# A change to a kernel

A Trainium2 kernel in raw Bass for eight cores. Each change is traced through the code before it is run; then its result is given, and at the end why.

## The inputs

From the reference program:

~~~python
kernel_name = 'mk_seq_preln_d1_jaxref_1024_db268a'
def setup_inputs(seed: int = 0):
    np.random.seed(seed)
    _w = jnp.asarray
    def _L0_attn_setup():
        import jax, jax.numpy as jnp
        import numpy as np
        NUM_HEADS = 1
        LN_EPS = 1e-05
        key = jax.random.key(seed)
        ks = jax.random.split(key, 4)
        B, L, D = (8, 4096, 1024)
        x = jax.random.normal(ks[0], (B, L, D), dtype=jnp.float32)
        qkv_w = jax.random.normal(ks[1], (3 * D, D), dtype=jnp.float32) * np.float32(np.sqrt(1.0 / D))
        qkv_b = jnp.zeros((3 * D,), dtype=jnp.float32)
        proj_w = jax.random.normal(ks[2], (D, D), dtype=jnp.float32) * np.float32(np.sqrt(1.0 / D))
        proj_b = jnp.zeros((D,), dtype=jnp.float32)
        return {'x': x, 'norm_w': jnp.ones((D,), dtype=jnp.float32), 'norm_b': jnp.zeros((D,), dtype=jnp.float32), 'qkv_w': qkv_w, 'qkv_b': qkv_b, 'proj_w': proj_w, 'proj_b': proj_b}
    _L0_attn_in = _L0_attn_setup()
    def _L0_ffn_setup():
        import jax, jax.numpy as jnp
        import numpy as np
        MANT_BITS = 8
        _PWL_X = jnp.linspace(-4.0, 4.0, 33, dtype=jnp.float32)
        _PWL_Y = 0.5 * _PWL_X * (1.0 + jax.lax.erf(_PWL_X / jnp.sqrt(jnp.float32(2.0))))
        def float2fix(x, mantissa_bits):
            s = jnp.float32(2.0 ** mantissa_bits)
            q = jnp.round(x * s) / s
            return x + jax.lax.stop_gradient(q - x)
        def pwlin_gelu_basic(x, mantissa_bits_in, mantissa_bits_out):
            xq = float2fix(x, mantissa_bits_in)
            y = jnp.interp(xq, _PWL_X, _PWL_Y)
            y = jnp.where(xq > 4.0, xq, jnp.where(xq < -4.0, jnp.float32(0.0), y))
            return float2fix(y, mantissa_bits_out)
        key = jax.random.key(seed)
        k_x, k_w1, k_b1, k_w2, k_b2 = jax.random.split(key, 5)
        dim, ff_dim = (1024, 4096)
        B, S = (32, 512)
        sc1 = 1.0 / np.sqrt(dim)
        sc2 = 1.0 / np.sqrt(ff_dim)
        return {'x': jax.random.normal(k_x, (B, S, dim), dtype=jnp.float32), 'w1': jax.random.uniform(k_w1, (dim, ff_dim), jnp.float32, -sc1, sc1), 'b1': jax.random.uniform(k_b1, (ff_dim,), jnp.float32, -sc1, sc1), 'w2': jax.random.uniform(k_w2, (ff_dim, dim), jnp.float32, -sc2, sc2), 'b2': jax.random.uniform(k_b2, (dim,), jnp.float32, -sc2, sc2)}
    _L0_ffn_in = _L0_ffn_setup()
    _d = {
        "L0_attn_x": _L0_attn_in["x"],
        "L0_attn_norm_w": _L0_attn_in["norm_w"],
        "L0_attn_norm_b": _L0_attn_in["norm_b"],
        "L0_attn_qkv_w": _L0_attn_in["qkv_w"],
        "L0_attn_qkv_b": _L0_attn_in["qkv_b"],
        "L0_attn_proj_w": _L0_attn_in["proj_w"],
        "L0_attn_proj_b": _L0_attn_in["proj_b"],
        "L0_ffn_w1": _L0_ffn_in["w1"],
        "L0_ffn_b1": _L0_ffn_in["b1"],
        "L0_ffn_w2": _L0_ffn_in["w2"],
        "L0_ffn_b2": _L0_ffn_in["b2"],
    }
    _x0 = _d["L0_attn_x"]
    _d["L0_attn_x"] = jax.random.normal(jax.random.fold_in(jax.random.key(seed), 1), (16, 2048, 1024), dtype=_x0.dtype)
    del _x0
    return _d
~~~

## The kernel

This version passes the check below. Parts that the changes do not touch are left out, as marked.

~~~python
import contextlib
import numpy as np
import ml_dtypes
import concourse.bass as bass
import concourse.mybir as mybir
from concourse.bass_utils import run_bass_kernel_spmd
F32 = mybir.dt.float32
BF16 = mybir.dt.bfloat16
I32 = mybir.dt.int32
AF = mybir.ActivationFunctionType
ALU = mybir.AluOpType
AX = mybir.AxisListType
T = 4096
TB = 2048
NB = 16
D = 1024
FF = 4096
NF = 32
LAG = 5
LAG0 = 8
N_TOKENS = [[24], [25, 26], [27], [28, 29], [30], [31], [], [], []]
NX = 4
NE = 5
RB_SLOT = [8, 4]
WQ_SLOTS = [10, 11, 12, 13]
HALF_SLOTS = [g for g in range(2, 16) if g not in WQ_SLOTS]
N_HALVES = len(HALF_SLOTS)
SCALE = float(np.float32(1.0) / np.float32(np.sqrt(np.float32(2048.0))))
EPS = 1e-5
BASE = 1152
CAP = 229344
OFF_Z = BASE
OFF_WQ = OFF_Z + 32768
OFF_WK = OFF_WQ + 16384
OFF_P = OFF_WK + 16384
OFF_GW = OFF_P + 16384
OFF_WV = OFF_GW + 16384
OFF_TM = OFF_WV + 16384
OFF_ZT = OFF_TM + 16384
OFF_N = OFF_ZT + 32768
OFF_EZ = OFF_N + 16384
OFF_RING = OFF_EZ + 4096
OFF_RB = OFF_RING + 6 * 4096
OFF_NW = OFF_RB + 4096
OFF_ROWS = OFF_NW + 4096
OFF_BVR = OFF_ROWS + 4096
OFF_SMALL = OFF_BVR + 2048
DTB = {F32: 4, BF16: 2, I32: 4}
LO = [0, 1, 2, 3]
HI = [4, 5, 6, 7]
XB = [LO, HI]
YB = [HI, LO]
G_GROUPS = [(0, 512, 1024, 0, 0), (1, 640, 1024, 1, 0), (7, 896, 1024, 1, 384), (2, 768, 1024, 2, 0),
            (6, 768, 1024, 2, 256), (3, 896, 1024, 3, 0), (5, 640, 1024, 3, 128), (3, 384, 896, 4, 0),
            (2, 256, 768, 5, 0), (4, 512, 1024, 6, 0), (1, 128, 640, 7, 0), (0, 0, 512, 8, 0)]
G_BANK = [[0, 1, 2, 3, 6, 5, 7, 4, 0], [2, 3, 1, 2, 3, 0, 1, 2, 3]]
G_ORDER = [0, 1, 2, 3, 4, 5, 6, 9, 7, 8, 10, 11]
G_SLOTS = [[0], [1, 2], [3, 4], [5, 6], [7], [8], [9], [10], [11]]
OUT0_SLOTS = {0: [0, 1], 1: [2], 2: [3], 3: [4], 4: [5], 6: [6], 7: [7], 8: [8]}
TR_PLACE = {7: (1, 0), 6: (2, 0), 5: (3, 0), 4: (0, 0), 3: (0, 512), 2: (3, 640), 1: (2, 768)}
RING_UNITS = ([("T", 0, k) for k in range(8)] + [("X", 1, t) for t in range(16)]
# ... lines 62 to 65 left out
UNIT = {unit: u for u, unit in enumerate(RING_UNITS)}
def score_pair(b, qt):
    return (XB[b] if qt % 4 < 2 else YB[b])[2 * (qt % 2)]
def n_bank(b, s):
    return [4, 5, 6, 7, 2, 3][s % 6] if b == 1 else s % 8
def n_slot(b, i):
    if b == 1:
        return i if i < 4 else i + 1
    return i if i < 8 else i + 2
def n_tile_of(b, s):
    return s if s < RB_SLOT[b] else s - 2 + b
def h_bank(n):
    if n < NE:
        return n % 2
    return 4 + (n % 4 if n < 32 else 2 * (n % 2))
def build_program():
    nc = bass.Bass("TRN2", target_bir_lowering=False, dynamic_dma_scratch_size=1024)
    def din(name, shape, dtype=F32):
        return nc.dram_tensor(name, shape, dtype, kind="ExternalInput").ap()
# ... lines 85 to 101 left out
    ys = nc.dram_tensor("ys", [T, D], F32, kind="ExternalOutput").ap()
    mscr = nc.dram_tensor("mscr", [2, TB], F32, kind="Internal").ap()
    rbscr = nc.dram_tensor("rbscr", [2, D], F32, kind="Internal").ap()
    z2scr = nc.dram_tensor("z2scr", [T, D], BF16, kind="Internal").ap()
    x1scr = nc.dram_tensor("x1scr", [T, D], F32, kind="Internal").ap()
    with contextlib.ExitStack() as stack:
        E = stack.enter_context
        def sb(name, shape, dtype, off):
            need = DTB[dtype]
            for s_ in shape[1:]:
                need *= s_
            assert off + need <= CAP, (name, off, need)
            return nc.alloc_sbuf_tensor_at(name, list(shape), dtype, offset=off)
        Z = sb("Z", [128, 16, 1024], BF16, OFF_Z)
# ... lines 116 to 122 left out
        mm_ = sb("mm_", [128, 8, 1024], BF16, OFF_TM)
        xo = [sb(f"xo{i}", [128, 1024], F32, OFF_TM + 4096 * i) for i in range(4)]
        zt = sb("zt", [128, 8, 2048], BF16, OFF_ZT)
        nn = sb("nn", [128, 8, 1024], BF16, OFF_N)
# ... lines 127 to 134 left out
        xin = [sb(f"xin{i}", [128, 1024], F32, xin_off[i]) for i in range(16)]
        rbb = sb("rbb", [128, 1024], F32, OFF_RB)
        b2b = sb("b2b", [128, 1024], F32, OFF_RB)
        nwb = sb("nwb", [128, 1024], F32, OFF_NW)
# ... lines 139 to 161 left out
        def kb_of(n):
            return kbe[n % 2] if n < NE else kb[(n - NE) % 3]
        def ga_of(n):
            return gae[n % 2] if n < NE else ga[(n - NE) % 3]
        def gb_of(n):
            return gbe[n % 2] if n < NE else gb[(n - NE) % 3]
        def rbits_of(n):
            return rbe[n % 2] if n < NE else rbits[(n - NE) % 5]
        small_next = [OFF_SMALL]
        def small(name, shape, dtype=F32):
            need = DTB[dtype]
            for s_ in shape[1:]:
                need *= s_
            off = small_next[0]
            small_next[0] = off + (need + 31) // 32 * 32
            return sb(name, shape, dtype, off)
# ... lines 178 to 186 left out
        mv = small("mv", [128, 32, 2])
        sd = small("sd", [128, 32])
        sr = small("sr", [128, 32])
        nms = small("nms", [128, 32])
        sdx = small("sdx", [128, 32])
        sx = small("sx", [128, 32])
        A1 = small("A1", [128, 32])
        A2 = small("A2", [128, 32])
        mv2 = small("mv2", [128, 32, 2])
        sd2 = small("sd2", [128, 32])
        sr2 = small("sr2", [128, 32])
        nms2 = small("nms2", [128, 32])
        mx = small("mx", [128, 16])
        mxb = small("mxb", [128, 16])
        su = small("su", [128, 16])
        rc = small("rc", [128, 16])
        sc = small("sc", [128, 8])
        colq = small("colq", [128, 8, 2], BF16)
        colk = small("colk", [128, 8, 2], BF16)
        bvn = small("bvn", [128, 8])
        bvs = small("bvs", [128, 8])
        ceps = small("ceps", [128, 1])
        ceps2 = small("ceps2", [128, 1])
        c025 = small("c025", [128, 1])
        ones = small("ones", [128, 1])
        warm = small("warm", [128, 1])
        pf = E(nc.psum_tensor("pf", [128, 4096], F32))
        def bank(i, n=512, off=0):
            return pf[:, 512 * i + off:512 * i + off + n]
        def bank16(i):
            return pf[:, 512 * i:512 * (i + 1)].bitcast(BF16)
        names = ["d_const", "d_nwb", "d_nbb", "d_rows", "d_pb", "d_rbst", "d_rbb", "d_b2", "d_ms", "d_half", "d_ye", "d_half1",
                 "pe_g", "pe_mt", "pe_tr", "pe_t1", "pe_sum", "pe_mv", "pe_s", "pe_m", "pe_n", "pe_rb", "pe_out",
                 "pe_h", "pe_y", "pe_o", "pe_z",
                 "v_set", "v_z", "v_mt", "v_bn", "v_st", "v_sr", "v_nms", "v_ap", "v_a12", "v_g", "v_t1", "v_sc", "v_col", "v_rows",
                 "v_max", "v_mb", "v_bv", "v_bvs", "v_bvr", "v_rc", "v_m", "v_n", "v_rb",
                 "v_acc", "v_x1", "v_bn2", "v_st2", "v_sr2", "v_bits", "v_ar", "v_d", "v_mul", "v_h", "v_u", "v_o",
                 "a_sd", "a_z", "a_sdx", "a_tr", "a_t1", "a_exp", "a_w", "a_m", "a_n", "a_tl", "a_sd2",
                 "a_z2", "a_k", "a_g", "a_i",
                 "g_acc", "g_ms", "g_nms", "g_nms2", "g_zt", "g_rb", "g_d", "g_b2"]
        S = {n: E(nc.semaphore(n)) for n in names}
        d_ring = [E(nc.semaphore(f"d_ring{i}")) for i in range(6)]
        d_x1st = [E(nc.semaphore(f"d_x1st{i}")) for i in range(4)]
        d_z2st = [E(nc.semaphore(f"d_z2st{i}")) for i in range(2)]
        d_z2cm = [E(nc.semaphore(f"d_z2cm{i}")) for i in range(2)]
        d_xh = [E(nc.semaphore(f"d_xh{i}")) for i in range(NX)]
        d_out = [E(nc.semaphore(f"d_out{i}")) for i in range(NX)]
        d_xin = [E(nc.semaphore(f"d_xin{i}")) for i in range(16)]
        d_mrow = [E(nc.semaphore(f"d_mrow{i}")) for i in range(4)]
        d_wq = [E(nc.semaphore(f"d_wq{i}")) for i in range(4)]
        d_wk = [E(nc.semaphore(f"d_wk{i}")) for i in range(2)]
        d_wv = [E(nc.semaphore(f"d_wv{i}")) for i in range(2)]
        d_p = [E(nc.semaphore(f"d_p{i}")) for i in range(2)]
        d_w1 = [E(nc.semaphore(f"d_w1{i}")) for i in range(8)]
        d_w2b = d_w1
        d_w2a = [E(nc.semaphore(f"d_w2a{i}")) for i in range(8)]
        def landed(eng, u):
            eng.wait_ge(d_ring[u % 6], 16 * (u // 6 + 1))
        def sync_program(s):
            def wait_slot(u):
                kind, b, i = RING_UNITS[u - 6]
                if kind == "T":
                    s.wait_ge(S["g_zt"], 16 * b + i + 1)
                elif kind == "X":
                    s.wait_ge(S["a_z"], 16 + i + 1)
                else:
                    s.wait_ge(S["a_tl"], 16 * b + i + 1)
            def load(u):
                if u >= 6:
                    wait_slot(u)
                kind, b, i = RING_UNITS[u]
                if kind == "T":
                    src = xt_h[b][128 * (i % 8):128 * (i % 8 + 1), 1024 * (i // 8):1024 * (i // 8 + 1)]
                else:
                    src = x_tile(16 * b + i)
                s.dma_start(out=ring[u % 6][:], in_=src).then_inc(d_ring[u % 6], 16)
            def store_means(b):
                s.wait_ge(S["v_mt"], b + 1)
                s.dma_start(out=mscr[b].rearrange("(t p) -> t p", p=128), in_=mt[:]).then_inc(S["d_ms"], 16)
            def load_mean_row(b, h):
                s.wait_ge(S["d_ms"], 16 * (b + 1))
                s.dma_start(out=mrow[2 * b + h][:],
                            in_=mscr[b, 1024 * h:1024 * (h + 1)].partition_broadcast(128)
                            ).then_inc(d_mrow[2 * b + h], 16)
            def load_bias_rows():
                s.dma_start(out=bqk[0:2, :], in_=bq2_h).then_inc(S["d_rows"], 16)
                s.dma_start(out=bqk[32:34, :], in_=bk2_h).then_inc(S["d_rows"], 16)
            def load_z2cm(c, js=range(8)):
                for j in js:
                    s.dma_start(out=z2cm[c % 2][:, j, :],
                                in_=z2scr[512 * c:512 * (c + 1), 128 * j:128 * (j + 1)],
                                transpose=True).then_inc(d_z2cm[c % 2], 16)
            def x_tile(g):
                return xs[128 * g:128 * (g + 1), :]
# ... lines 281 to 292 left out
            store_means(0)
            s.dma_start(out=rbb[:, 256:512], in_=pbg_h).then_inc(S["d_pb"], 16)
            load_mean_row(0, 0)
            for u in range(UNIT["X", 1, 6]):
                load(u)
            s.wait_ge(S["pe_s"], 8)
            load_mean_row(0, 1)
            for u in range(UNIT["X", 1, 6], UNIT["T", 0, 8] + 6):
                load(u)
            def store_z2(g):
                s.wait_ge(S["a_z2"], g + 1)
                s.dma_start(out=z2scr[128 * g:128 * (g + 1), :], in_=z2b[g % 2][:]).then_inc(d_z2st[g % 2], 16)
            def out_stores(b):
                u = UNIT["T", 0, 8] + 6 if b == 0 else UNIT["O", 1, 6]
                for m in range(16):
                    g = 16 * b + m
                    last = min(UNIT["O", b, min(m + 1, 15)] + 6, UNIT["O", b, 15])
                    while u <= last:
                        load(u)
                        u += 1
                    if b == 0 and m == 8:
                        store_means(1)
                    if b == 1 and m == 11:
                        s.wait_ge(S["pe_out"], 24)
                        s.wait_ge(S["a_i"], NE)
                        s.dma_start(out=yt[:, 0:NE, 0, :, :].rearrange("p r t k -> p r (t k)"), in_=ye[:]
                                    ).then_inc(S["d_ye"], 16)
                    s.wait_ge(S["v_x1"], g + 1)
                    s.dma_start(out=x1scr[128 * g:128 * (g + 1), :], in_=xo[g % 4][:]).then_inc(d_x1st[g % 4], 16)
                    if m >= 1:
                        store_z2(g - 1)
                store_z2(16 * b + 15)
            out_stores(0)
            s.wait_ge(S["pe_out"], 16)
            load_bias_rows()
            s.wait_ge(S["v_g"], 24)
            load_mean_row(1, 0)
            for u in range(UNIT["T", 1, 0], UNIT["T", 1, 6]):
                load(u)
            load_mean_row(1, 1)
            s.wait_ge(S["g_rb"], 16)
            s.wait_ge(S["v_x1"], 16)
            s.dma_start(out=rbb[:, 256:512], in_=pbg_h).then_inc(S["d_pb"], 16)
            for u in range(UNIT["T", 1, 6], UNIT["O", 1, 0]):
                load(u)
            s.wait_ge(S["g_zt"], 24)
            s.wait_ge(d_z2st[0], 128)
            s.wait_ge(d_z2st[1], 128)
            load_z2cm(0, range(4))
            s.wait_ge(S["pe_s"], 16)
            load_z2cm(0, range(4, 8))
            for u in range(UNIT["O", 1, 0], UNIT["O", 1, 6]):
                load(u)
            out_stores(1)
            s.wait_ge(S["g_rb"], 32)
            s.dma_start(out=b2b[:], in_=b2b_h).then_inc(S["d_b2"], 16)
            s.wait_ge(S["a_tl"], 32)
            for i in range(4):
                s.wait_ge(d_x1st[i], 128)
            for i in range(2):
                s.wait_ge(d_z2st[i], 256)
            def half_tile(ap, c, k):
                r = 128 * (4 * c + k % 4)
                return ap[r:r + 128, 512 * (k // 4):512 * (k // 4 + 1)]
            def load_half(n):
                if n >= NX:
                    s.wait_ge(d_out[n % NX], 16 * (n // NX))
                s.dma_start(out=xh[n % NX][:], in_=half_tile(x1scr, n // 8, n % 8)).then_inc(d_xh[n % NX], 16)
            load_z2cm(1)
            for n in range(NX - 1):
                load_half(n)
            for n in range(64):
                c, k = n // 8, n % 8
                if k == 0 and c < 6:
                    s.wait_ge(S["pe_h"], 32 * (c + 1))
                    load_z2cm(c + 2)
                if n + NX - 1 < 64:
                    load_half(n + NX - 1)
                if n < 63:
                    s.wait_ge(S["v_o"], n + 1)
                    s.dma_start(out=half_tile(ys, c, k), in_=xh[n % NX][:]).then_inc(d_out[n % NX], 16)
            for p in range(2):
                s.wait_ge(S["v_o"], 64 + p)
                s.dma_start(out=half_tile(ys, 7, 7)[:, 256 * p:256 * (p + 1)],
                            in_=xh[63 % NX][:, 256 * p:256 * (p + 1)]).then_inc(d_out[63 % NX], 16)
            for i in range(NX):
                s.wait_ge(d_out[i], 16 * len(range(i, 64, NX)) + (16 if i == 63 % NX else 0))
        def tensor_program(t):
            def g_mm(b, idx, tile, start, stop):
                row, c0, c1, gb_, off = G_GROUPS[idx]
                first = off == 0
                return t.matmul(bank(G_BANK[b][gb_], c1 - c0, off), Z[:, tile, 128 * row:128 * (row + 1)],
                                Z[:, tile, c0:c1], start=start, stop=stop, skip_group_check=not first)
            def transposes(b, j):
                if j == 7 or b == 1:
                    t.wait_ge(S["d_const"], 48)
                bk, off = TR_PLACE[j]
                out = bank16(bk)
                for i in range(j):
                    mm = t.transpose(out[:, off + 128 * i:off + 128 * (i + 1)], gm[:, i, 128 * j:128 * (j + 1)],
                                     ident[:])
                mm.then_inc(S["pe_tr"], 1)
            def col_sums(b, bk):
                if b == 0:
                    t.wait_ge(S["v_acc"], 3)
                else:
                    t.wait_ge(S["g_acc"], N_HALVES + 22)
                for j in range(8):
                    mm = t.matmul(bank(bk, 1, j), acc[:, 128 * j:128 * (j + 1)], ones[:], start=True, stop=True)
                mm.then_inc(S["pe_sum"], 1)
            def mean_rows(b):
                t.wait_ge(S["g_ms"], 5 * (b + 1))
                for i in range(3):
                    mm = t.matmul(pf[0:16, 256:384], mpart[:, i, :], ident[:], start=(i == 0), stop=(i == 2),
                                  skip_group_check=True)
                mm.then_inc(S["pe_mt"], 1)
# ... lines 409 to 447 left out
            def score_biases(b, qt):
                pair = score_pair(b, qt)
                first = qt % 4 >= 2
                if qt in (6, 7):
                    t.wait_ge(S["a_exp"], 8 * b + qt - 3)
                for h in range(2):
                    mm = t.matmul(bank(pair + h), rq[32 * h:32 * h + 2, 128 * qt:128 * (qt + 1)],
                                  rk[32 * h:32 * h + 2, 512 * h:512 * (h + 1)], start=first, stop=not first)
                if not first:
                    mm.then_inc(S["pe_s"], 1)
# ... lines 458 to 471 left out
            def wait_m(b, i):
                t.wait_ge(S["v_m"] if i % 2 else S["a_m"], 8 * b + i // 2 + 1)
# ... lines 474 to 493 left out
            def wait_n_slot(b, s):
                if s == RB_SLOT[b]:
                    t.wait_ge(S["v_rb"], b + 1)
                else:
                    j = n_tile_of(b, s)
                    t.wait_ge(S["v_n"] if j % 2 else S["a_n"], 8 * b + j // 2 + 1)
            def w1_col(ft, j):
                o = 512 * (j % 2) + 128 * (ft % 4)
                return slice(o, o + 128)
            def ffn1(c, ft):
                n = 32 * c + ft
                if n >= 33:
                    t.wait_ge(S["a_k"], n - 1 if n >= 34 else 31)
                elif n >= NE + 4:
                    t.wait_ge(S["a_k"], n - 3)
                elif 2 <= n < NE:
                    t.wait_ge(S["a_k"], n - 1)
                if c == 0 and ft % 4 == 0:
                    t.wait_ge(d_w1[ft // 4], 32)
# ... lines 513 to 545 left out
            def n_stage_0():
                n_first(0)
                for s in range(4, 18):
                    if s == 9:
                        continue
                    if s >= 8:
                        wait_n_slot(0, 1 if s == 17 else s - 8)
                    n_tile(0, s)
            def n_stage_1():
                n_first(1)
                t.wait_ge(d_z2cm[0], 128)
                ffn1(0, 0)
                for s in range(4, 17):
                    if s >= 6:
                        wait_n_slot(1, s - 6)
                    n_tile(1, s)
                    if s % 2 == 1 and s < 13:
                        ffn1(0, (s - 3) // 2)
            def out_tile(b, m):
# ... lines 565 to 568 left out
                if m % 8 == 0:
                    t.wait_ge(S["g_zt"], g + 8)
                for d in range(8):
                    if b == 1 and m == 0 and d == 0:
                        t.wait_ge(S["a_k"], NE)
                    if m == 0:
                        t.wait_ge(S["a_n"], 8 * b + max(d + 1, 6))
# ... lines 576 to 663 left out
            def y_tile(c, ft, tt):
                q, r = ft // 8, ft % 8
                return yt[:, r, q, tt, :] if c % 2 == 0 else yt[:, r, tt, q, :]
            def first_half(c, ft):
                t.wait_ge(S["a_i"], 32 * c + ft + 1)
                if c == 0 and ft == 0:
                    t.wait_ge(S["d_ye"], 16)
# ... lines 671 to 680 left out
            def last_quarter(r, p):
                if r == 0 and p == 0:
                    t.wait_ge(S["v_u"], 62)
                for q in range(4):
                    mm = t.matmul(bank([7, 4][p], 256), y_tile(7, 8 * q + r, 3),
                                  w2[1][:, 4 * r + q, 256 * p:256 * (p + 1)],
                                  start=(r == 0 and q == 0), stop=(r == 7 and q == 3))
                if r == 7:
                    mm.then_inc(S["pe_z"], 1)
            def second_half(c, tt, r):
                if r == 0:
# ... lines 692 to 695 left out
                    else:
                        t.wait_ge(S["a_k"], 30 + 2 * tt)
                if c == 0 and tt == 0:
                    t.wait_ge(d_w2b[r], 48)
                if tt == 0:
                    t.wait_ge(S["a_i"], 32 * c + 24 + r + 1)
                for q in range(4):
                    mm = t.matmul(bank(HALF1_BANKS[tt % 2]), y_tile(c, 8 * q + r, tt), w2[1][:, 4 * r + q, :],
# ... lines 704 to 742 left out
        def vector_program(v):
# ... lines 744 to 764 left out
            def finish_stats(g):
                v.wait_ge(S["a_sd"], g + 1)
                v.reciprocal(out=sr[:, g:g + 1], in_=sd[:, g:g + 1]).then_inc(S["v_sr"], 1)
                if 1 <= g < 16:
                    return
                v.wait_ge(S["v_sr"], g + 1)
                v.tensor_scalar(out=nms[:, g:g + 1], in0=mv[:, g, 0:1], scalar1=sr[:, g:g + 1], scalar2=-1.0,
                                op0=ALU.mult, op1=ALU.mult).then_inc(S["v_nms"], 1)
            def accumulate_last(k):
                if k == 12:
                    v.wait_ge(S["g_acc"], N_HALVES + 7)
                    v.wait_ge(S["a_z"], 16)
                else:
                    v.wait_ge(S["v_acc"], k - 12)
                v.tensor_tensor(out=acc[:], in0=acc[:], in1=Z[:, k + 1, :], op=ALU.add).then_inc(S["v_acc"], 1)
            def mean_evict(b):
                v.wait_ge(S["pe_mt"], b + 1)
                if b == 1:
                    v.wait_ge(S["d_ms"], 16)
                v.tensor_copy(out=mt[:], in_=pf[0:16, 256:384]).then_inc(S["v_mt"], 1)
            def residual_scales(b):
                o = slice(16 * b, 16 * (b + 1))
                v.wait_ge(S["a_sdx"], b + 1)
                v.reciprocal(out=sx[:, o], in_=sdx[:, o]).then_inc(S["v_ap"], 1)
                v.wait_ge(S["v_ap"], b + 1)
                v.tensor_scalar(out=A1[:, o], in0=sx[:, o], scalar1=1.0, scalar2=None, op0=ALU.add)
                v.scalar_tensor_tensor(out=A2[:, o], in0=mv[:, o, 0], scalar=-1.0, in1=sx[:, o],
                                       op0=ALU.mult, op1=ALU.mult).then_inc(S["v_a12"], 1)
            def gram_evict(b, idx):
                row, c0, c1, gb_, off = G_GROUPS[idx]
                v.scalar_tensor_tensor(out=gm[:, row, c0:c1], in0=bank(G_BANK[b][gb_], c1 - c0, off),
                                       scalar=nwc[:, row:row + 1], in1=nwb[:, c0:c1],
                                       op0=ALU.mult, op1=ALU.mult).then_inc(S["v_g"], 1)
            def t1_evict(b, i):
                h, d = i // 8, 7 - i % 8 if b == 0 else i % 8
                if b == 1 and h == 0:
                    v.wait_ge(d_x1st[d // 2], 64)
                    v.wait_ge(S["a_z2"], 12 + d // 2 + 1)
                v.wait_ge(S["pe_t1"], 16 * b + i + 1)
                v.tensor_copy(out=t1m[:, d, 512 * h:512 * (h + 1)],
                              in_=bank(YB[b][3 - i % 4])).then_inc(S["v_t1"], 1)
            def columns(b, bk):
# ... lines 807 to 816 left out
                v.scalar_tensor_tensor(out=colq[:, :, 0], in0=nbc, scalar=2048.0, in1=sc[:],
                                       op0=ALU.mult, op1=ALU.add).then_inc(S["v_col"], 1)
            def query_row(b, h, p):
                o = 512 * YB[b][3]
                v.scalar_tensor_tensor(out=rq[p:p + 2, 512 * h:512 * (h + 1)], in0=bqk[0:2, 512 * h:512 * (h + 1)],
                                       scalar=c2[:], in1=pf[32 * h:32 * h + 2, o:o + 512], op0=ALU.mult,
                                       op1=ALU.add).then_inc(S["v_rows"], 1)
            def key_row(b, h):
                o, p = 512 * YB[b][3], 64 + 32 * h
                v.tensor_tensor(out=rk[32 * h:32 * h + 2, 512 * h:512 * (h + 1)], in0=pf[p:p + 2, o:o + 512],
                                in1=bqk[32:34, 512 * h:512 * (h + 1)], op=ALU.add).then_inc(S["v_rows"], 1)
            def bias_rows(b):
                v.wait_ge(S["d_rows"], 32 * (b + 1))
                if b == 1:
                    v.wait_ge(S["pe_s"], 8)
                    v.wait_ge(S["g_zt"], 16)
                v.wait_ge(S["pe_mv"], b + 1)
                query_row(b, 0, 0)
# ... lines 835 to 839 left out
            def row_maximum(b, qt):
                n = 8 * b + qt
                pair = score_pair(b, qt)
                v.wait_ge(S["pe_s"], n + 1)
                v.reduce_max(out=mx[:, n:n + 1], in_=pf[:, 512 * pair:512 * pair + 1024],
                             axis=AX.X).then_inc(S["v_max"], 1)
                v.wait_ge(S["v_max"], n + 1)
                v.tensor_scalar(out=mxb[:, n:n + 1], in0=mx[:, n:n + 1], scalar1=-SCALE, scalar2=None,
                                op0=ALU.mult).then_inc(S["v_mb"], 1)
            def row_scale(b, qt):
                n = 8 * b + qt
                v.wait_ge(S["a_exp"], n + 1)
                v.reciprocal(out=rc[:, n:n + 1], in_=su[:, n:n + 1]).then_inc(S["v_rc"], 1)
            def softmax(b, between):
                row_maximum(b, 0)
                for qt in range(1, 8):
                    between(qt - 1)
                    row_maximum(b, qt)
                    row_scale(b, qt - 1)
                row_scale(b, 7)
            def bias_v(j):
                v.wait_ge(d_wv[j // 4], 32)
                if j == 0:
                    v.wait_ge(S["d_nbb"], 16)
                else:
                    v.wait_ge(S["v_bv"], j)
                v.scalar_tensor_tensor(out=junk[:], in0=wv[:, j, :], scalar=1.0, in1=nbb[:], op0=ALU.mult,
                                       op1=ALU.mult, accum_out=bvn[:, j:j + 1]).then_inc(S["v_bv"], 1)
            def bias_v_rows():
                v.wait_ge(S["v_bv"], 8)
                v.tensor_tensor(out=bvs[:], in0=bvn[:], in1=bvc, op=ALU.add).then_inc(S["v_bvs"], 1)
                v.wait_ge(S["v_bvs"], 1)
                for j in range(8):
                    v.tensor_scalar(out=bvr[:, j, :], in0=ident[:, 0:32], scalar1=0.0, scalar2=bvs[:, j:j + 1],
                                    op0=ALU.mult, op1=ALU.add).then_inc(S["v_bvr"], 1)
            def m_evict(b, i):
                v.wait_ge(S["pe_m"], 16 * b + i + 1)
                v.tensor_copy(out=mm_[:, i // 2, 512 * (i % 2):512 * (i % 2 + 1)],
                              in_=bank((XB[b] + YB[b])[i % 8])).then_inc(S["v_m"], 1)
            def n_evict(b, i):
                v.wait_ge(S["pe_n"], 16 * b + i + 1)
                if i == 1:
                    v.wait_ge(S["g_zt"], 8 if b == 0 else 32)
                v.tensor_scalar(out=nn[:, i // 2, 512 * (i % 2):512 * (i % 2 + 1)],
                                in0=bank(n_bank(b, n_slot(b, i))), scalar1=nwc[:, i // 2:i // 2 + 1],
                                scalar2=None, op0=ALU.mult).then_inc(S["v_n"], 1)
            def rb_evict(b):
                v.wait_ge(S["d_pb"], 16 * (b + 1))
                v.wait_ge(S["pe_rb"], b + 1)
                o = 512 * n_bank(b, RB_SLOT[b])
                v.tensor_tensor(out=rbb[:, 0:256], in0=pf[:, o:o + 256], in1=rbb[:, 256:512],
                                op=ALU.add).then_inc(S["v_rb"], 1)
            def x1_tile(b, m):
                g = 16 * b + m
                pair = YB[b][2 * (m % 2)]
                v.wait_ge(S["pe_out"], g + 1)
                v.wait_ge(S["g_rb"], g + 1)
                v.scalar_tensor_tensor(out=xo[g % 4][:], in0=pf[:, 512 * pair:512 * pair + 1024],
                                       scalar=sr[:, g:g + 1], in1=xo[g % 4][:], op0=ALU.mult,
                                       op1=ALU.add).then_inc(S["v_x1"], 1)
            def x1_scale(g):
                v.wait_ge(S["a_sd2"], g + 1)
                v.reciprocal(out=sr2[:, g:g + 1], in_=sd2[:, g:g + 1]).then_inc(S["v_sr2"], 1)
            def x1_stats(g):
                v.wait_ge(S["v_x1"], g + 1)
                if g >= 2:
                    v.wait_ge(S["v_st2"], g - 1)
                else:
                    v.wait_ge(S["v_st"], 32)
                for h in range(2):
                    v.bn_stats(out=bn[g % 2][:, h, :], in_=xo[g % 4][:, 512 * h:512 * (h + 1)]
                               ).then_inc(S["v_bn2"], 1)
                v.wait_ge(S["v_bn2"], 2 * g + 2)
                v.bn_aggr(out=mv2[:, g, :], in_=bn[g % 2][:]).then_inc(S["v_st2"], 1)
            def out_stage(b):
                for m in range(16):
                    if b == 0:
                        for k in OUT0_SLOTS.get(m, []):
                            v.wait_ge(S["pe_g"], 12 + G_SLOTS[k][-1] + 1)
                            for idx in G_SLOTS[k]:
                                gram_evict(1, idx)
                        if m == 0:
                            columns(1, 0)
                            mean_evict(1)
                    x1_tile(b, m)
                    if m >= 1:
                        x1_scale(16 * b + m - 1)
                    x1_stats(16 * b + m)
                x1_scale(16 * b + 15)
            stats(0)
            finish_stats(0)
            v.wait_ge(S["v_nms"], 1)
            v.tensor_scalar(out=Z[:, 0, 512:1024], in0=xin[0][:, 512:1024], scalar1=sr[:, 0:1], scalar2=nms[:, 0:1],
                            op0=ALU.mult, op1=ALU.add).then_inc(S["v_z"], 1)
            stats(1)
            finish_stats(1)
# ... lines 936 to 993 left out
            def low_bits(n):
                v.wait_ge(S["a_k"], n + 1)
                if n < NE:
                    if n >= 2:
                        v.wait_ge(S["a_i"], n - 1)
                elif n >= NE + 5:
                    v.wait_ge(S["a_i"], n - 4)
                elif n >= NE + 3:
                    v.wait_ge(d_z2st[n - NE - 3], 256)
                elif n == NE + 2:
                    v.wait_ge(S["a_tl"], 32)
                v.tensor_scalar(out=rbits_of(n)[:], in0=kb_of(n)[:], scalar1=63, scalar2=None,
                                op0=ALU.bitwise_and).then_inc(S["v_bits"], 1)
            def high_bits(n):
                v.wait_ge(S["v_bits"], n + 1)
                v.tensor_scalar(out=kb_of(n)[:], in0=kb_of(n)[:], scalar1=-64, scalar2=None,
                                op0=ALU.bitwise_and).then_inc(S["v_ar"], 1)
            def difference(n):
                v.wait_ge(S["a_g"], n + 1)
                v.tensor_tensor(out=gb_of(n)[:], in0=gb_of(n)[:], in1=ga_of(n)[:],
                                op=ALU.subtract).then_inc(S["v_d"], 1)
            def weigh(n):
                if n < 32:
                    v.wait_ge(S["v_d"], n + 1)
                else:
                    v.wait_ge(S["g_d"], n - 31)
                v.scalar_tensor_tensor(out=gb_of(n)[:], in0=rbits_of(n)[:], scalar=4.0, in1=gb_of(n)[:],
                                       op0=ALU.mult, op1=ALU.mult).then_inc(S["v_mul"], 1)
            def interpolate(n):
                v.wait_ge(S["v_mul"], n + 1)
                v.scalar_tensor_tensor(out=rbits_of(n)[:], in0=ga_of(n)[:], scalar=256.0, in1=gb_of(n)[:],
                                       op0=ALU.mult, op1=ALU.add).then_inc(S["v_h"], 1)
            def early_bits(n):
                low_bits(n)
                high_bits(n)
            def early_values(n):
                difference(n)
                weigh(n)
                interpolate(n)
# ... lines 1033 to 1044 left out
            def out_quarter(p):
                cs = slice(256 * p, 256 * (p + 1))
                v.wait_ge(S["pe_z"], p + 1)
                v.wait_ge(S["v_o"], 63 + p)
                v.tensor_tensor(out=ub[:, cs], in0=bank([7, 4][p], 256),
                                in1=b2b[:, 512 + 256 * p:768 + 256 * p], op=ALU.add).then_inc(S["v_u"], 1)
                v.wait_ge(S["v_u"], 64 + p)
                v.wait_ge(d_xh[63 % NX], 16 * (63 // NX + 1))
                v.scalar_tensor_tensor(out=xh[63 % NX][:, cs], in0=ub[:, cs], scalar=float(2.0 ** -8),
                                       in1=xh[63 % NX][:, cs], op0=ALU.mult, op1=ALU.add).then_inc(S["v_o"], 1)
            def out_half(n):
                c, h, tt = n // 8, (n % 8) // 4, n % 4
# ... lines 1057 to 1062 left out
                if n == 0:
                    v.wait_ge(S["g_b2"], 1)
                    v.wait_ge(S["a_tl"], 32)
                if n >= 1:
                    v.wait_ge(S["v_o"], n)
                v.tensor_tensor(out=ub[:], in0=bank([5, 7][tt % 2] if h else tt),
                                in1=b2b[:, 512 * h:512 * (h + 1)], op=ALU.add).then_inc(S["v_u"], 1)
                v.wait_ge(S["v_u"], n + 1)
                v.wait_ge(d_xh[n % NX], 16 * (n // NX + 1))
                v.scalar_tensor_tensor(out=xh[n % NX][:], in0=ub[:], scalar=float(2.0 ** -8),
                                       in1=xh[n % NX][:], op0=ALU.mult, op1=ALU.add).then_inc(S["v_o"], 1)
            out_steps = {4: 0, 5: 1, 7: 2, 8: 3, 10: 4, 16: 5, 24: 6}
            for n in range(NE, 259):
# ... lines 1076 to 1097 left out
        def scalar_program(a):
            a.wait_ge(S["v_set"], 1)
            a.activation(out=warm[:], in_=ceps[:], func=AF.Sqrt)
            def std(g):
                a.wait_ge(S["v_st"], g + 1)
                a.activation(out=sd[:, g:g + 1], in_=mv[:, g, 1:2], func=AF.Sqrt, bias=ceps2[:],
                             scale=float(1.0 + EPS)).then_inc(S["a_sd"], 1)
            def normalise(g):
                if 1 <= g < 16:
                    a.wait_ge(S["g_nms"], g)
                else:
                    a.wait_ge(S["v_nms"], 1 if g == 0 else g - 14)
# ... lines 1110 to 1124 left out
            def std_residual(b):
                o = slice(16 * b, 16 * (b + 1))
                a.wait_ge(S["v_st"], 16 * (b + 1))
                a.activation(out=sdx[:, o], in_=mv[:, o, 1], func=AF.Sqrt, bias=ceps[:],
                             scale=1.0).then_inc(S["a_sdx"], 1)
            def mirror(b, j):
                bk, off = TR_PLACE[j]
                a.wait_ge(S["pe_tr"], 7 * b + 8 - j)
                a.activation(out=gm[:, j, 0:128 * j], in_=bank16(bk)[:, off:off + 128 * j], func=AF.Copy,
                             scale=1.0).then_inc(S["a_tr"], 1)
            def t1_evict(b, i):
                h, d = i // 8, 7 - i % 8 if b == 0 else i % 8
                if b == 1 and h == 0:
                    a.wait_ge(d_x1st[d // 2], 64)
                    a.wait_ge(S["a_z2"], 12 + d // 2 + 1)
                a.wait_ge(S["pe_t1"], 16 * b + i + 1)
                a.activation(out=t1m[:, d, 512 * h:512 * (h + 1)], in_=bank(YB[b][3 - i % 4]), func=AF.Copy,
                             scale=1.0).then_inc(S["a_t1"], 1)
            def weights(b, qt):
                n = 8 * b + qt
                a.wait_ge(S["v_rc"], n + 1)
                a.activation(out=wsm[:, qt, :], in_=eb[n % 2][:], func=AF.Copy,
                             scale=rc[:, n:n + 1]).then_inc(S["a_w"], 1)
# ... lines 1148 to 1165 left out
            def m_evict(b, i):
                a.wait_ge(S["pe_m"], 16 * b + i + 1)
                a.activation(out=mm_[:, i // 2, 512 * (i % 2):512 * (i % 2 + 1)],
                             in_=bank((XB[b] + YB[b])[i % 8]), func=AF.Copy, scale=1.0).then_inc(S["a_m"], 1)
            def n_evict(b, i):
                a.wait_ge(S["pe_n"], 16 * b + i + 1)
                if i == 0:
                    a.wait_ge(S["v_bv"], 8)
                    a.wait_ge(S["g_zt"], 8 if b == 0 else 32)
                    a.wait_ge(S["v_rows"], 6 * (b + 1))
                a.activation(out=nn[:, i // 2, 512 * (i % 2):512 * (i % 2 + 1)],
                             in_=bank(n_bank(b, n_slot(b, i))), func=AF.Copy,
                             scale=nwc[:, i // 2:i // 2 + 1]).then_inc(S["a_n"], 1)
            def store_row(b):
                a.wait_ge(S["v_rb"], b + 1)
                for q in range(4):
                    a.dma_start(out=rbscr[b:b + 1, 256 * q:256 * (q + 1)],
                                in_=rbb[32 * q:32 * q + 1, 0:256]).then_inc(S["d_rbst"], 16)
            def spread_row(b):
                a.wait_ge(S["d_rbst"], 64 * (b + 1))
                a.dma_start(out=rbb[:], in_=rbscr[b].partition_broadcast(128)).then_inc(S["d_rbb"], 16)
            def residual(b, m):
                g = 16 * b + m
# ... lines 1189 to 1194 left out
                if m >= 4:
                    a.wait_ge(d_x1st[g % 4], 64 * b + 16 * (m // 4))
                    a.wait_ge(S["a_z2"], g - 3)
                a.activation(out=xo[g % 4][:], in_=ring[u % 6][:], func=AF.Identity, bias=A2[:, g:g + 1],
                             scale=A1[:, g:g + 1]).then_inc(S["a_tl"], 1)
            def std2(g):
                a.wait_ge(S["v_st2"], g + 1)
                a.activation(out=sd2[:, g:g + 1], in_=mv2[:, g, 1:2], func=AF.Sqrt, bias=ceps[:],
                             scale=1.0).then_inc(S["a_sd2"], 1)
            def normalise2(b, g):
                m = g - 16 * b
                a.wait_ge(S["g_nms2"], g + 1)
                if m == 0:
                    a.wait_ge(S["pe_sum"], 2)
                    a.wait_ge(S["a_w"], 8 * (b + 1))
                if m >= 2:
                    a.wait_ge(d_z2st[g % 2], 128 * b + 16 * (m // 2))
                a.activation(out=z2b[g % 2][:], in_=xo[g % 4][:], func=AF.Identity, bias=nms2[:, g:g + 1],
                             scale=sr2[:, g:g + 1]).then_inc(S["a_z2"], 1)
            def hidden(n):
                if n == 0:
                    a.wait_ge(S["v_set"], 2)
                a.wait_ge(S["pe_h"], n + 1)
                if n >= NE + 3 or 2 <= n < NE:
                    a.wait_ge(S["a_g"], n - (2 if n >= NE else 1))
                a.activation(out=kb_of(n)[:], in_=bank(h_bank(n)), func=AF.Identity,
                             bias=b1x[:, n % 32:n % 32 + 1], scale=256.0).then_inc(S["a_k"], 1)
            def gelus(n):
                a.wait_ge(S["v_ar"], n + 1)
                if n >= NE + 3 or 2 <= n < NE:
                    a.wait_ge(S["v_h"], n - (2 if n >= NE else 1))
                elif n == NE + 2:
                    a.wait_ge(S["a_tl"], 32)
                a.activation(out=ga_of(n)[:], in_=kb_of(n)[:], func=AF.Gelu, scale=float(2.0 ** -8))
                a.activation(out=gb_of(n)[:], in_=kb_of(n)[:], func=AF.Gelu, bias=c025[:],
                             scale=float(2.0 ** -8)).then_inc(S["a_g"], 1)
            def activations(n):
                c, q, r = n // 32, n % 32 // 8, n % 8
                a.wait_ge(S["v_h"], n + 1)
                if c >= 1:
                    a.wait_ge(S["pe_y"], n - 31)
                if n < NE:
                    a.activation(out=ye[:, n, :], in_=rbits_of(n)[:], func=AF.Copy, scale=1.0).then_inc(S["a_i"], 1)
                    return
                a.activation(out=yt[:, r, q, :, :] if c % 2 == 0 else yt[:, r, :, q, :],
                             in_=rbits_of(n)[:].rearrange("p (a b) -> p a b", a=4), func=AF.Copy,
                             scale=1.0).then_inc(S["a_i"], 1)
            def out_stage(b):
                residual(b, 0)
# ... lines 1244 to 1328 left out
        def gpsimd_program(g_):
            def token_shift(g):
                g_.wait_ge(S["v_sr"], g + 1)
                g_.tensor_scalar(out=nms[:, g:g + 1], in0=mv[:, g, 0:1], scalar1=sr[:, g:g + 1], scalar2=-1.0,
                                 op0=ALU.mult, op1=ALU.mult).then_inc(S["g_nms"], 1)
            def accumulate_half(k, h):
                cs = slice(512 * h, 512 * (h + 1))
                g_.wait_ge(S["a_z"], k + 2)
                if k == 0:
                    g_.wait_ge(S["v_z"], 1)
                else:
                    g_.wait_ge(S["g_acc"], 2 * k - 1 + h)
                g_.tensor_tensor(out=acc[:, cs], in0=Z[:, 0, cs] if k == 0 else acc[:, cs], in1=Z[:, k + 1, cs],
                                 op=ALU.add).then_inc(S["g_acc"], 1)
            def accumulate(b, ks):
                if b == 1:
                    g_.wait_ge(S["a_w"], 8)
                for k in ks:
                    t0 = k + 1
                    g_.wait_ge(S["a_z"], 16 * b + t0 + 1)
                    if b == 0 or k >= 1:
                        g_.wait_ge(S["g_acc"], N_HALVES + (7 + k if b else k - N_HALVES // 2))
                    g_.tensor_tensor(out=acc[:], in0=Z[:, 0, :] if k == 0 else acc[:], in1=Z[:, t0, :],
                                     op=ALU.add).then_inc(S["g_acc"], 1)
            def split_means(b):
                m = mv[:, 16 * b:16 * (b + 1), 0]
                g_.wait_ge(S["v_st"], 16 * (b + 1))
                if b == 1:
                    g_.wait_ge(S["pe_mt"], 1)
                g_.tensor_copy(out=mpart[:, 0, :], in_=m).then_inc(S["g_ms"], 1)
                g_.wait_ge(S["g_ms"], 5 * b + 1)
                g_.tensor_tensor(out=mrest[0][:], in0=m, in1=mpart[:, 0, :], op=ALU.subtract).then_inc(S["g_ms"], 1)
                g_.wait_ge(S["g_ms"], 5 * b + 2)
                g_.tensor_copy(out=mpart[:, 1, :], in_=mrest[0][:]).then_inc(S["g_ms"], 1)
                g_.wait_ge(S["g_ms"], 5 * b + 3)
                g_.tensor_tensor(out=mrest[1][:], in0=mrest[0][:], in1=mpart[:, 1, :],
                                 op=ALU.subtract).then_inc(S["g_ms"], 1)
                g_.wait_ge(S["g_ms"], 5 * b + 4)
                g_.tensor_copy(out=mpart[:, 2, :], in_=mrest[1][:]).then_inc(S["g_ms"], 1)
            def centre(b, k):
                u = UNIT["T", b, k]
                h, j = k // 8, k % 8
                if j == 0:
                    g_.wait_ge(d_mrow[2 * b + h], 16)
                    if b == 1:
                        g_.wait_ge(S["pe_out"], 8 * (h + 1))
                landed(g_, u)
                g_.tensor_tensor(out=zt[:, j, 1024 * h:1024 * (h + 1)], in0=ring[u % 6][:], in1=mrow[2 * b + h][:],
                                 op=ALU.subtract).then_inc(S["g_zt"], 1)
            def pair(w, i):
                return w[:, 2 * i:2 * i + 2, :].rearrange("p a b -> p (a b)")
            def load_wq(i):
                h, j = i // 2, 4 * (i % 2)
                g_.dma_start(out=wq[:, h, j:j + 4, :].rearrange("p a b -> p (a b)"),
                             in_=wq_h[i]).then_inc(d_wq[i], 16)
            def load_wk(i):
                g_.dma_start(out=pair(wk, i), in_=wk_h[i]).then_inc(d_wk[i // 2], 16)
            def load_wv(i):
                g_.dma_start(out=pair(wv, i), in_=wv_h[i]).then_inc(d_wv[i // 2], 16)
            def load_p(i):
                g_.dma_start(out=pair(pw, i), in_=p_h[i]).then_inc(d_p[i // 2], 16)
            def load_w1(i):
                g_.dma_start(out=pair(w1, i), in_=w1_h[i]).then_inc(d_w1[i // 2], 16)
            def load_w2a(k):
                g_.dma_start(out=w2[0][:, 4 * k:4 * k + 4, :].rearrange("p a b -> p (a b)"),
                             in_=w2_h[0, k]).then_inc(d_w2a[k], 16)
            def load_w2b(r):
                g_.wait_ge(d_w1[r], 32)
                g_.dma_start(out=w2[1][:, 4 * r:4 * r + 4, :].rearrange("p a b -> p (a b)"),
                             in_=w2_h[1, r]).then_inc(d_w2b[r], 16)
            def add_row(b, m):
                g = 16 * b + m
                g_.wait_ge(S["a_tl"], g + 1)
                g_.tensor_tensor(out=xo[g % 4][:], in0=xo[g % 4][:], in1=rbb[:], op=ALU.add).then_inc(S["g_rb"], 1)
            def scale_tile(g):
                g_.wait_ge(S["v_sr2"], g + 1)
                g_.tensor_scalar(out=nms2[:, g:g + 1], in0=mv2[:, g, 0:1], scalar1=sr2[:, g:g + 1],
                                 scalar2=-1.0, op0=ALU.mult, op1=ALU.mult).then_inc(S["g_nms2"], 1)
            for g in range(1, 16):
                token_shift(g)
                if g in WQ_SLOTS:
                    load_wq(WQ_SLOTS.index(g))
                elif g in HALF_SLOTS:
                    k = HALF_SLOTS.index(g)
                    accumulate_half(k // 2, k % 2)
            split_means(0)
            for k in range(5, 9):
                accumulate(0, [k])
                load_wk(k - 5)
            for k in range(9, 12):
                accumulate(0, [k])
                load_wv(k - 9)
            load_wv(3)
            for i in range(4):
                load_p(i)
            for k in range(8):
                centre(0, k)
            accumulate(1, range(15))
            split_means(1)
            centre(0, 8)
            g_.wait_ge(S["d_rbb"], 16)
            add_row(0, 0)
            add_row(0, 1)
            centre(0, 9)
            add_row(0, 2)
            for m in range(1, 17):
                scale_tile(m - 1)
                if m + 2 < 16:
                    add_row(0, m + 2)
                if m < 7:
                    centre(0, 9 + m)
            g_.wait_ge(S["pe_g"], 24)
            for k in range(16):
                if k % 2 == 0:
                    load_w1(k // 2)
                centre(1, k)
            g_.wait_ge(d_z2cm[0], 128)
            g_.wait_ge(S["pe_mv"], 2)
            g_.wait_ge(S["pe_s"], 16)
            for i in range(8, 16):
                load_w1(i)
            g_.wait_ge(S["pe_m"], 32)
            for k in range(2):
                load_w2a(k)
            g_.wait_ge(S["d_rbb"], 32)
            add_row(1, 0)
            add_row(1, 1)
            add_row(1, 2)
            for m in range(1, 17):
                scale_tile(15 + m)
                if m + 2 < 16:
                    add_row(1, m + 2)
            for i in range(2):
                g_.wait_ge(d_z2st[i], 256)
            for i in range(4):
                g_.wait_ge(d_x1st[i], 128)
            g_.wait_ge(S["d_ye"], 16)
            for k in range(2, 4):
                load_w2a(k)
            g_.wait_ge(d_z2cm[1], 128)
            for k in range(4, 8):
                load_w2a(k)
            for k in range(8):
                load_w2b(k)
            g_.wait_ge(S["d_b2"], 16)
            g_.tensor_scalar(out=b2b[:], in0=b2b[:], scalar1=256.0, scalar2=None,
                             op0=ALU.mult).then_inc(S["g_b2"], 1)
            for n in range(32, 256):
                g_.wait_ge(S["a_g"], n + 1)
                g_.tensor_tensor(out=gb_of(n)[:], in0=gb_of(n)[:], in1=ga_of(n)[:],
                                 op=ALU.subtract).then_inc(S["g_d"], 1)
        blk = E(nc.Block())
        blk.sync(sync_program)
        blk.tensor(tensor_program)
        blk.vector(vector_program)
        blk.scalar(scalar_program)
        blk.gpsimd(gpsimd_program)
    return nc
_CACHE = {}
def kernel(L0_attn_x, L0_attn_norm_w, L0_attn_norm_b, L0_attn_qkv_w, L0_attn_qkv_b,
           L0_attn_proj_w, L0_attn_proj_b, L0_ffn_w1, L0_ffn_b1, L0_ffn_w2, L0_ffn_b2):
    def f32(a):
        return np.ascontiguousarray(np.asarray(a, dtype=np.float32))
    x = f32(L0_attn_x)
# ... lines 1493 to 1496 left out
    def bcast(row):
        return np.ascontiguousarray(np.broadcast_to(row[None, :], (128, D)))
    def col(vec):
        return vec.reshape(-1, 128).T
    def pairs(slices):
        return f32(slices.reshape(-1, 2, 128, D).transpose(0, 2, 1, 3)).reshape(-1, 128, 2 * D)
# ... lines 1503 to 1530 left out
~~~

## The check

Each version is built for the chip and then run in the instruction-level simulator with its race detector on. The run must end, and the outputs must be finite and agree with the reference within bounds. A version can fail by a data race, a semaphore race, a deadlock, NaN or inf, wrong values, a read of memory that it has not written, or a refusal by the build. The simulator fills memory that was never written with NaN and refuses most reads of bytes that still belong to an earlier tile.

## Change 1, to the kernel above

~~~diff
--- before.py
+++ after.py
@@ -222,7 +222,7 @@
                  "v_max", "v_mb", "v_bv", "v_bvs", "v_bvr", "v_rc", "v_m", "v_n", "v_rb",
                  "v_acc", "v_x1", "v_bn2", "v_st2", "v_sr2", "v_bits", "v_ar", "v_d", "v_mul", "v_h", "v_u", "v_o",
                  "a_sd", "a_z", "a_sdx", "a_tr", "a_t1", "a_exp", "a_w", "a_m", "a_n", "a_tl", "a_sd2",
-                 "a_z2", "a_k", "a_g", "a_i",
+                 "a_z2", "a_k", "a_g", "a_i", "v_row",
                  "g_acc", "g_ms", "g_nms", "g_nms2", "g_zt", "g_rb", "g_d", "g_b2"]
         S = {n: E(nc.semaphore(n)) for n in names}
         d_ring = [E(nc.semaphore(f"d_ring{i}")) for i in range(6)]
@@ -344,7 +344,8 @@
             for u in range(UNIT["O", 1, 0], UNIT["O", 1, 6]):
                 load(u)
             out_stores(1)
-            s.wait_ge(S["g_rb"], 32)
+            s.wait_ge(S["g_rb"], 31)
+            s.wait_ge(S["v_row"], 1)
             s.dma_start(out=b2b[:], in_=b2b_h).then_inc(S["d_b2"], 16)
             s.wait_ge(S["a_tl"], 32)
             for i in range(4):
@@ -892,8 +893,14 @@
             def x1_tile(b, m):
                 g = 16 * b + m
                 pair = YB[b][2 * (m % 2)]
+                if g == 16:
+                    v.wait_ge(S["d_rbb"], 32)
+                    v.wait_ge(S["a_tl"], 17)
+                    v.tensor_tensor(out=xo[0][:], in0=xo[0][:], in1=rbb[:], op=ALU.add).then_inc(S["v_row"], 1)
+                    v.wait_ge(S["v_row"], 1)
+                else:
+                    v.wait_ge(S["g_rb"], g + 1 if g < 16 else g)
                 v.wait_ge(S["pe_out"], g + 1)
-                v.wait_ge(S["g_rb"], g + 1)
                 v.scalar_tensor_tensor(out=xo[g % 4][:], in0=pf[:, 512 * pair:512 * pair + 1024],
                                        scalar=sr[:, g:g + 1], in1=xo[g % 4][:], op0=ALU.mult,
                                        op1=ALU.add).then_inc(S["v_x1"], 1)
@@ -1451,7 +1458,6 @@
             for k in range(2):
                 load_w2a(k)
             g_.wait_ge(S["d_rbb"], 32)
-            add_row(1, 0)
             add_row(1, 1)
             add_row(1, 2)
             for m in range(1, 17):
~~~

### Trace

1. The diff in order.
 - Names list: adds one semaphore, `v_row`.
 - `sync_program`: the wait before the `b2b` load drops from `g_rb` 32 to 31 and gains `v_row` 1.
 - `x1_tile`: for g = 16 the vector engine waits `d_rbb` 32 and `a_tl` 17, adds `rbb` into `xo[0]`, increments `v_row` and waits on it. For other g the wait is `g_rb` at g+1 (g < 16) or g (g > 16). The `pe_out` wait moves behind these.
 - `gpsimd_program`: `add_row(1, 0)` is removed, and with it one `a_tl` 17 wait and one `g_rb` increment.

2. Semaphore name and supply. `v_row` differs from the existing `v_rows`, so the dict has no duplicate key. The printed names now come to 86, and the printed lists (`d_ring` 6, `d_x1st` 4, `d_z2st` 2, `d_z2cm` 2, `d_xh` 4, `d_out` 4, `d_xin` 16, `d_mrow` 4, `d_wq` 4, `d_wk`, `d_wv` and `d_p` 2 each, `d_w1` 8, `d_w2a` 8) to 68, with `d_w2b` an alias. That is 154 of the 256 semaphores per core that the Trainium skill's architecture overview gives, of which some are reserved.

3. Counts on `g_rb`. Batch 0 is untouched: `add_row(0, 0)`, `(0, 1)`, `(0, 2)`, then `add_row(0, m + 2)` for m = 1 to 13, which is 16 increments. In batch 1 the calls are now m = 1, 2, then 3 to 15, which is 15 increments. The total is 31.
 - g = 0 waits 1 and g = 15 waits 16, as before.
 - g = 17: `add_row(1, 1)` is increment 17, and the wait is `g` = 17.
 - g = 24: `add_row(1, 8)` is increment 24, and the wait is 24.
 - g = 31: `add_row(1, 15)` is increment 31, and the wait is 31.
 Sync's earlier `s.wait_ge(S["g_rb"], 16)` still means the whole of batch 0, since increment 16 is `add_row(0, 15)`. The shift by one is consistent.

4. Does any printed wait still ask for 32? The printed waits on `g_rb` are the two in sync and the one in `x1_tile`. Parts of `residual`, `out_stage` and the tensor program are left out; nothing printed asks for more than 31.

5. Who writes `xo[0]` before the new add? `residual(1, 0)` writes `xo[g % 4]` with g = 16 and increments `a_tl`. Batch 0 gives 16 increments of `a_tl`, so `a.wait`-free counting puts `residual(1, 0)` at exactly 17. `v.wait_ge(S["a_tl"], 17)` therefore holds until that activation has completed, its increment being attached to the instruction itself. Earlier users of those bytes (`mm_` lies at the same `OFF_TM`) had to be ordered before `residual(1, 0)` itself; those lines are partly left out, but the new write comes after that activation and so inherits the order.

6. Who writes `rbb` before the new read? `spread_row(1)` does: `a.dma_start(out=rbb[:], ...)` with +16 on `d_rbb`, the second such DMA. Could 32 be met by other increments? Only two DMAs raise it, 16 each, so 32 needs every share of both. The DMA page of the Trainium skill says that only the full count means all data has landed, and 32 is the full count of both. The read is covered by `v.wait_ge(S["d_rbb"], 32)`.

7. Same-engine hazard. The add writes `xo[0]`, and the following `scalar_tensor_tensor` reads and rewrites it. The Trainium skill's VectorE page warns that the pipeline DRAIN does not make a same-engine read after write safe. Between the two stands `v.wait_ge(S["v_row"], 1)`, and `v_row` is raised only by the add, once. This closes the read and the second write together. In front of the add stands the `x1_scale(15)` reciprocal from batch 0 and the work between the stages; none of the printed work before it touches `xo[0]` without `d_x1st` or `a_z2` having passed through the residual.

8. Legality of the operand. Both inputs and the output are float32 [128, 1024] in SBUF. All start at partition 0, so the two-SBUF-inputs-in-different-quadrants hang on that page does not arise. `out` equals `in0` exactly, elementwise, as in the Pool form it replaces. No PSUM operand is involved.

9. Readers of `rbb` against its overwrite by `b2b`. `b2b` and `rbb` share `OFF_RB`. After the change, the batch 1 readers of the row that `spread_row(1)` writes are 15 Pool adds and one vector add. Could the DMA start with the vector add unfinished? `s.wait_ge(S["v_row"], 1)` answers for that add, and `g_rb` 31 for all Pool adds. The scalar's `store_row(1)` read precedes `spread_row(1)` through `d_rbst` 128. The overwrite is ordered.

10. Orders that the removed path gave. Formerly `g_rb` 17 also told the vector engine that Pool had passed `centre(1, *)`, the `load_w1` and `load_w2a(0..1)` issues. Now only g = 16 lacks this; g = 17 waits `g_rb` 17 from `add_row(1, 1)`, later in the same Pool stream. What does the vector engine do in between? `x1_tile(16)` reads the PSUM pair under `pe_out` 17 and rewrites `xo[0]`; `x1_stats(16)` reads `xo[0]` under `v_x1` 17 and writes `bn[0]` and `mv2[:, 16, :]`. Pool touches `mv2[:, 16]` only in `scale_tile(16)`, which waits `v_sr2` 17. None of these bytes is a Pool target at that point. The weight DMAs were never awaited by `g_rb`, so no protection for them was lost.

11. Pool's own side. After `d_rbb` 32, it goes to `add_row(1, 1)`, which waits `a_tl` 18; that is above 17, so dropping the earlier wait loses nothing. Pool's remaining `d_rbb` wait still guards its reads.

12. Cycles. The vector engine at g = 16 needs `d_rbb` 32 (scalar DMA, fed by `rb_evict(1)`, whose slot lies ahead of the batch 1 out stage for Pool's old add to have been reachable), `a_tl` 17 and `pe_out` 17. The former path needed the same three plus Pool's progress, since Pool itself waited `d_rbb` 32 and `a_tl` 17. The new requirements are a subset, so no new edge closes a loop. `scale_tile(16)` waits `v_sr2` 17, raised by `x1_scale(16)` after `x1_tile(17)`; that needs `add_row(1, 1)`, which Pool issues before `scale_tile(16)`. Sync waits for `v_row` after `out_stores(1)`, which has already waited `v_x1` 32, so that wait is satisfied on arrival.

13. Later users of `xo[0]`. The store waits `v_x1` 17, which follows the add. `residual(1, 4)` waits `d_x1st[0]` at 64 + 16 = 80, the fifth store of that slot (g = 16), and `a_z2` 17. Both follow the add.

14. Values. `xo[0]` still receives residual plus `rbb`, then plus `sr * pf`, in the same float32 order; only the adding engine differs.

15. Weighing: no fault follows from the printed lines. The riskiest new access is the vector read of `rbb` for tile 16, closed at its start by `v.wait_ge(S["d_rbb"], 32)` and at its end by `s.wait_ge(S["v_row"], 1)`. What remains open is an unseen `g_rb` wait in the omitted lines. The forecast is that the version passes.

Verdict before the run: it passes the check (chance of passing: 94 in 100).

### Result

The version passed the check. It also gave the right result on a Trainium2 chip.

## Why change 1 passed

A near version failed with a semaphore race:

~~~text
SemaphoreRace: DVE (I-8963) waits for semaphore $182 rb_add >= 17, which can be met by DVE (I-8961) (incremented it to 17) and also by Pool (I-15365) (incremented it to 18): on hardware the wait may pass after either.
~~~

From that version to this one:

~~~diff
--- before.py
+++ after.py
@@ -223,6 +223,6 @@
                  "v_acc", "v_x1", "v_bn2", "v_st2", "v_sr2", "v_bits", "v_ar", "v_d", "v_mul", "v_h", "v_u", "v_o",
                  "a_sd", "a_z", "a_sdx", "a_tr", "a_t1", "a_exp", "a_w", "a_m", "a_n", "a_tl", "a_sd2",
-                 "a_z2", "a_k", "a_g", "a_i",
-                 "g_acc", "g_ms", "g_nms", "g_nms2", "g_zt", "rb_add", "g_d", "g_b2"]
+                 "a_z2", "a_k", "a_g", "a_i", "v_row",
+                 "g_acc", "g_ms", "g_nms", "g_nms2", "g_zt", "g_rb", "g_d", "g_b2"]
         S = {n: E(nc.semaphore(n)) for n in names}
         d_ring = [E(nc.semaphore(f"d_ring{i}")) for i in range(6)]
@@ -331,5 +331,5 @@
                 load(u)
             load_mean_row(1, 1)
-            s.wait_ge(S["rb_add"], 16)
+            s.wait_ge(S["g_rb"], 16)
             s.wait_ge(S["v_x1"], 16)
             s.dma_start(out=rbb[:, 256:512], in_=pbg_h).then_inc(S["d_pb"], 16)
@@ -345,5 +345,6 @@
                 load(u)
             out_stores(1)
-            s.wait_ge(S["rb_add"], 32)
+            s.wait_ge(S["g_rb"], 31)
+            s.wait_ge(S["v_row"], 1)
             s.dma_start(out=b2b[:], in_=b2b_h).then_inc(S["d_b2"], 16)
             s.wait_ge(S["a_tl"], 32)
@@ -896,7 +897,9 @@
                     v.wait_ge(S["d_rbb"], 32)
                     v.wait_ge(S["a_tl"], 17)
-                    v.tensor_tensor(out=xo[0][:], in0=xo[0][:], in1=rbb[:], op=ALU.add).then_inc(S["rb_add"], 1)
+                    v.tensor_tensor(out=xo[0][:], in0=xo[0][:], in1=rbb[:], op=ALU.add).then_inc(S["v_row"], 1)
+                    v.wait_ge(S["v_row"], 1)
+                else:
+                    v.wait_ge(S["g_rb"], g + 1 if g < 16 else g)
                 v.wait_ge(S["pe_out"], g + 1)
-                v.wait_ge(S["rb_add"], g + 1)
                 v.scalar_tensor_tensor(out=xo[g % 4][:], in0=pf[:, 512 * pair:512 * pair + 1024],
                                        scalar=sr[:, g:g + 1], in1=xo[g % 4][:], op0=ALU.mult,
@@ -1404,5 +1407,5 @@
                 g = 16 * b + m
                 g_.wait_ge(S["a_tl"], g + 1)
-                g_.tensor_tensor(out=xo[g % 4][:], in0=xo[g % 4][:], in1=rbb[:], op=ALU.add).then_inc(S["rb_add"], 1)
+                g_.tensor_tensor(out=xo[g % 4][:], in0=xo[g % 4][:], in1=rbb[:], op=ALU.add).then_inc(S["g_rb"], 1)
             def scale_tile(g):
                 g_.wait_ge(S["v_sr2"], g + 1)
~~~

The weakest place is the vector engine's own add on `xo[0]` at g = 16, followed on the same engine by `scalar_tensor_tensor`, which reads those bytes. The VectorE skill page says the DRAIN does not make a same-engine read after write safe, so this version has a semaphore prove that add done. `v.wait_ge(S["v_row"], 1)` does: only that add raises `v_row`, once. All other tiles wait on `g_rb`, raised by Pool alone, so the counts of `g + 1 if g < 16 else g` line up with `add_row` order.

The near version let both engines raise `rb_add`: the vector add and Pool's `add_row`. The message names the pair: DVE (I-8963) waits `rb_add >= 17`, met by DVE (I-8961) or by Pool (I-15365). Pool's increment, to 18 in that run, is `add_row(1, 1)`, its first of batch 1, which waits on `d_rbb` 32 and `a_tl` 18, not on the vector add. If Pool came first, the count would reach 17 with the vector add unfinished, and the next instruction could read stale `xo[0]` (not run on a chip).

The rule comes from the message: a wait must not be satisfiable by either of two unordered increments without the other. One semaphore per producing engine satisfies it here.

The trace in hindsight. The forecast was right. Step 7 decided it, with "`v_row` is raised only by the add, once"; step 3 closes the Pool side with 16 + 15 = 31 increments. One passage of step 7 is false: "none of the printed work before it touches `xo[0]` without `d_x1st` or `a_z2` having passed through the residual". The vector engine's `m_evict(1, 1)` and `m_evict(1, 3)` write the second halves, 1024 bytes each, of rows 0 and 1 of `mm_`, and these two rows of 2048 bytes are exactly the 4096 bytes of `xo[0]` at `OFF_TM`. Step 5 carries the order through `a_tl` 17, resting partly on left-out lines of `residual`. The pass settles for the simulator step 4's doubt about an unseen `g_rb` wait for 32, and step 12's cycle question, which leaned on partly unseen lines.

To carry over. When one of a series of adds moves to another engine, check that each wait's count can be reached only by the increments it means: a count that can be reached with either of two unordered increments missing cannot prove which add finished, and the same-engine read after write still needs a wait that covers the write, or an explicit drain.
